# A change to a kernel

A Trainium2 kernel in raw Bass. Each change is traced through the code before it is run; then its result is given, and at the end why.

## The inputs

From the reference program:

~~~python
kernel_name = 'mk_gnn_ffn_d1_gnn_r8_6e23d5'
~~~

The reference program's inputs, by name, type and shape:

~~~text
x: float32 [6250, 256]
src: int32 [100000]
dst: int32 [100000]
edge_attr_256: float32 [100000, 256]
L0_gnn_W1: float32 [512, 256]
L0_gnn_b1: float32 [256]
L0_gnn_W2: float32 [256, 256]
L0_gnn_b2: float32 [256]
L0_gnn_W3: float32 [256, 256]
L0_gnn_b3: float32 [256]
L0_ffn_W_fx: float32 [256, 512]
L0_ffn_b_fx: float32 [512]
L0_ffn_W_x: float32 [256, 512]
L0_ffn_b_x: float32 [512]
L0_ffn_W_slice: float32 [64, 64]
L0_ffn_b_slice: float32 [64]
L0_ffn_W_q: float32 [64, 64]
L0_ffn_W_k: float32 [64, 64]
L0_ffn_W_v: float32 [64, 64]
L0_ffn_W_out: float32 [512, 256]
L0_ffn_b_out: float32 [256]
L0_ffn_temperature: float32 [1, 8, 1, 1]
~~~

## The kernel

This version passes the check below. Parts that the changes do not touch are left out, as marked.

~~~python
from contextlib import ExitStack
import concourse.bass as bass
from concourse import mybir
F32 = mybir.dt.float32
BF16 = mybir.dt.bfloat16
I32 = mybir.dt.int32
ALU = mybir.AluOpType
ACT = mybir.ActivationFunctionType
AX = mybir.AxisListType
P = 128
UNROLL = 4
WINDOW = 64
ROWS_PER_PART = 2
GROUP = P * ROWS_PER_PART
CHUNK_GROUPS = 4
CHUNK_PAIRS = CHUNK_GROUPS // 2
SUBTILES = CHUNK_GROUPS * ROWS_PER_PART
SUM_BANKS = (0, 1)
TURN_BANKS = (2, 3, 6, 7)
EPS_LN = 1e-5
EPS_NORM = 1e-5
CREDIT = 16
WHOLE = 40
PAIRED = 84
def past(t, n):
    return not isinstance(t, int) or t >= n
def before(t, n):
    return not isinstance(t, int) or t < n
def sums_ahead(c, groups):
    if isinstance(c, int):
        return 2 * min(c, PAIRED) + CHUNK_GROUPS * max(0, c - PAIRED)
    return c * 2 if groups == 2 else c * CHUNK_GROUPS - 2 * PAIRED
def run_chunks(eng, step, peel_front, last_trip, total, apart=False):
    for t in range(peel_front * UNROLL):
# ... lines 35 to 45 left out
    for t in range(last_trip * UNROLL, total):
        step(t, t % UNROLL, t // UNROLL, CHUNK_GROUPS)
def run_steps(eng, step, total, peel_front, loop_trips):
    first = peel_front * UNROLL
    for t in range(first):
        step(t, t % UNROLL, t // UNROLL)
    with eng.Fori(peel_front, peel_front + loop_trips) as i:
        for s in range(UNROLL):
            step(i * UNROLL + s, s, i)
    for t in range((peel_front + loop_trips) * UNROLL, total):
        step(t, t % UNROLL, t // UNROLL)
def build(nc, x, dst, edges, w1, b1, w2, b2, w3, b3, w_fx, b_fx, w_x, b_x, w_slice, b_slice,
          w_q, w_k, w_v, w_out, b_out, temperature, out):
    N, F = x.shape
    E = edges.shape[0]
    KF = F // P
    H = temperature.shape[1]
    D, G = w_slice.shape
    S = H * G
    PAIRS = S // P
    TILES = -(-N // P)
    NPAD = TILES * P
    LAST_ROWS = N - (TILES - 1) * P
    GROUPS = -(-E // GROUP)
    LAST_EDGES = E - (GROUPS - 1) * GROUP
    LAST_PARTS = LAST_EDGES // ROWS_PER_PART
    CHUNKS = -(-GROUPS // CHUNK_GROUPS)
    CHUNK_EDGES = CHUNK_GROUPS * GROUP
    FULL_CHUNKS = E // CHUNK_EDGES
    TAIL_GROUPS = GROUPS - FULL_CHUNKS * CHUNK_GROUPS
    EDGE_TRIPS = FULL_CHUNKS // UNROLL
    PAIRED_TRIPS = PAIRED // UNROLL
    FEW = CHUNKS - PAIRED
    ALL_SUMS = 2 * PAIRED + CHUNK_GROUPS * (FULL_CHUNKS - PAIRED) + TAIL_GROUPS
    WIDE = 488
    WIDES = -(-(N + WINDOW) // WIDE)
    AGG = WIDE * WIDES
    CLEAR_A = KF * AGG * 5 // 8
    SCALE = float(D) ** -0.5
    assert F == KF * P and P == 2 * G and D == G and S == 512 and AGG >= N + WINDOW
    assert LAST_EDGES % ROWS_PER_PART == 0 and 2 * EDGE_TRIPS == TILES - 1
    MLP_CHUNKS = (TILES - 1) // 4
    with ExitStack() as ctx:
        def sb(name, shape, dt=F32):
            return ctx.enter_context(nc.sbuf_tensor(name, shape, dt))
        def sem(name):
            return ctx.enter_context(nc.semaphore(name))
        x_sb = sb("x_sb", [P, TILES, F])
        big = sb("big", [P, KF * AGG + KF * NPAD])
        agg = big[:, 0:KF * AGG].rearrange("p (h n) -> p h n", h=KF)
        h1x = big[:, KF * AGG:].rearrange("p (h n) -> p h n", h=KF)
        sw_t = big[:, 0:PAIRS * NPAD].rearrange("p (j n) -> p j n", j=PAIRS)
        tmp = big[:, KF * AGG:]
        rel_one, rel_two, rel_few = [tmp[:, 1024 * n:1024 * (n + 1)] for n in (1, 2, 3)]
        dst_one, dst_two, dst_few = [tmp[:, 2872 + 1024 * n:2872 + 1024 * (n + 1)].bitcast(I32) for n in (1, 2, 7)]
        ring_mem = sb("ring_mem", [P, UNROLL * CHUNK_GROUPS * ROWS_PER_PART * F])
        ring = ring_mem[:, :].rearrange("p (s g k f) -> p s g k f", s=UNROLL, g=CHUNK_GROUPS, k=ROWS_PER_PART)
        ring8 = ring_mem[:, :].rearrange("p (s t f) -> p s t f", s=UNROLL, t=SUBTILES)
        def part(start, size):
            return ring_mem[:, start:start + size]
        h1_t = part(0, 1024).rearrange("p (m n) -> p m n", m=KF)
        h2_t = part(1024, 1024).rearrange("p (m n) -> p m n", m=KF)
        wfx_sb = part(2048, 1024).rearrange("p (k n) -> p k n", k=KF)
        wout_sb = part(3072, 1024).rearrange("p (j n) -> p j n", j=PAIRS)
# ... lines 110 to 114 left out
        sw_sum = part(4864, 512)
        soft = part(5376, 2048).rearrange("p (b n) -> p b n", b=UNROLL)
        xn_t = part(7424, 512).rearrange("p (b k n) -> p b k n", b=2, k=KF)
        b3_bc = sw_sum[:, 0:F]
# ... lines 119 to 129 left out
        v_blk = part(6400, 512).rearrange("p (j n) -> p j n", j=PAIRS)
        att = part(6912, 512)
        a_blk = part(7424, 512).rearrange("p (j n) -> p j n", j=PAIRS)
        stage = soft
        o_sb = h1_t.rearrange("p m n -> p (m n)").rearrange("p (b f) -> p b f", b=UNROLL)
        side = sb("side", [P, 3072])
        hot = side[:, 0:UNROLL * SUBTILES * WINDOW].rearrange("p (b t n) -> p b t n", b=UNROLL, t=SUBTILES)
        win_sb = side[:, 2048:3072].rearrange("p (b n) -> p b n", b=2)
        wc = side[:, 0:1024].rearrange("p (k n) -> p k n", k=KF)
        c_bc = side[:, 1024:1536]
        w1b_sb = side[:, 1536:2048].rearrange("p (k n) -> p k n", k=KF)
        m_blk = side[:, 2048:3072].rearrange("p (j n) -> p j n", j=PAIRS)
        w2_sb = part(5376, 512).rearrange("p (k n) -> p k n", k=KF)
        w3_sb = part(5888, 512).rearrange("p (k n) -> p k n", k=KF)
        xn = sb("xn", [P, UNROLL, F])
        xo = xn
        vw = xn[:, :, :]
        ln_t = sb("ln_t", [P, KF, 2 * P])
        w1a_sb = sb("w1a_sb", [P, KF, F])
        wx = [part(4096, 512), part(7424, 512)]
        wx_t = part(6400, 1024).rearrange("p (k j n) -> p k j n", k=KF, j=PAIRS)
        bx_rep = side[:, 2048:2560].rearrange("p (j n) -> p j n", j=PAIRS)
        fold_mem = part(7936, 256)
        blk_s = fold_mem[:, 0:128]
        bx_col = fold_mem[:, 128:132]
        bsl_bc = fold_mem[:, 132:196]
        temp_bc = fold_mem[:, 196:204]
        inv_temp = fold_mem[:, 204:212]
        ident = sb("ident", [P, P])
        ones = sb("ones", [P, 1])
        iota_w = sb("iota_w", [P, WINDOW])
# ... lines 161 to 193 left out
        ps = ctx.enter_context(nc.psum_tensor("ps", [P, 8, 512], F32))
# ... lines 195 to 249 left out
        xn2_ready = sem("xn2_ready")
        tp_ready = sem("tp_ready")
        xn_t_ready = sem("xn_t_ready")
        logits_ready = sem("logits_ready")
        biased = sem("biased")
        max_ready = sem("max_ready")
        shifted = sem("shifted")
        exp_ready = sem("exp_ready")
        total_ready = sem("total_ready")
        recip_ready = sem("recip_ready")
        sw_ready = sem("sw_ready")
        xn_used = sem("xn_used")
        sw_tp = sem("sw_tp")
        sw_t_ready = sem("sw_t_ready")
        sw_summed = sem("sw_summed")
        att_v = sem("att_v")
        att_a = sem("att_a")
        att_t = sem("att_t")
        att_p = sem("att_p")
        att_clear = sem("att_clear")
        staged = sem("staged")
        xo_ready = sem("xo_ready")
        y_psum = sem("y_psum")
        y_ready = sem("y_ready")
        y_out = [sem(f"y_out{q}") for q in range(2)]
        block = ctx.enter_context(nc.Block())
        def tiles_of(t0, n):
            return x_sb[:, bass.ds(t0, n), :]
        @block.sync
        def _(sp):
            def chunk_rows(c, groups):
                rows = edges[bass.ds(c * CHUNK_EDGES, CHUNK_EDGES), :]
                return rows.rearrange("(g p k) f -> p g (k f)", g=groups, p=P) if groups > 1 else rows.rearrange(
                    "(p k) f -> p (k f)", p=P)
            def slot(s, groups):
                to = ring8[:, s].rearrange("p t f -> p (t f)")
                return to.rearrange("p (g x) -> p g x", g=groups) if groups > 1 else to
            sp.dma_start(dst_one[0:WHOLE, :], dst[0:WHOLE * CHUNK_EDGES].rearrange("(c e) -> c e", e=CHUNK_EDGES)
                         ).then_inc(dst0_in, 16)
            def rest_of_dst():
                sp.wait_ge(dst_clear, 1)
                sp.dma_start(dst_two[0:PAIRED - WHOLE, :], dst[WHOLE * CHUNK_EDGES:PAIRED * CHUNK_EDGES].rearrange(
                    "(c e) -> c e", e=CHUNK_EDGES)).then_inc(dst_in, 16)
                sp.dma_start(dst_few[0:FEW - 1, :], dst[PAIRED * CHUNK_EDGES:FULL_CHUNKS * CHUNK_EDGES].rearrange(
                    "(c e) -> c e", e=CHUNK_EDGES)).then_inc(dst_in, 16)
                row = dst.rearrange("(a e) -> a e", a=1)
                tail = E - FULL_CHUNKS * CHUNK_EDGES
                sp.dma_start(dst_few[FEW - 1:FEW, 0:tail], row[:, E - tail:E]).then_inc(dst_in, 16)
                sp.dma_start(dst_few[FEW - 1:FEW, tail:TAIL_GROUPS * GROUP],
                             row[:, E - (TAIL_GROUPS * GROUP - tail):E]).then_inc(dst_in, 16)
            def chunk(c, s, i, groups):
                if past(c, UNROLL):
                    sp.wait_ge(win_psum, c - UNROLL + 1)
                if before(c, FULL_CHUNKS):
# ... lines 304 to 341 left out
            def reload(c, groups):
                sp.wait_ge(gen_group, c + 1)
                sp.dma_start(slot(0, groups), chunk_rows(c, groups)).then_inc(gen_e_in, 16)
                ids = dst[bass.ds(c * CHUNK_EDGES, CHUNK_EDGES)]
                if groups > 1:
                    sp.dma_start(g_dst.rearrange("p (g k) -> p g k", g=groups),
                                 ids.rearrange("(g p k) -> p g k", g=groups, p=P)).then_inc(gen_d_in, 16)
                else:
                    sp.dma_start(g_dst, ids.rearrange("(p k) -> p k", p=P)).then_inc(gen_d_in, 16)
# ... lines 351 to 373 left out
            sp.wait_ge(win_psum, CHUNKS)
            sp.wait_ge(fold_t, 1)
            sp.dma_start(wfx_sb, w_fx.rearrange("(k p) n -> p k n", p=P)).then_inc(late_in, 16)
            sp.dma_start(wout_sb, w_out.rearrange("(j p) n -> p j n", p=P)).then_inc(late_in, 16)
            sp.dma_start(bout_bc, b_out.rearrange("(a n) -> a n", a=1).broadcast_to([P, F])).then_inc(late_in, 16)
            bfx = b_fx.rearrange("(j h c) -> h j c", h=2, c=D)
            for hh in range(2):
                sp.dma_start(bfx_bc[hh * G:(hh + 1) * G], bfx[hh:hh + 1].broadcast_to([G, PAIRS, D])
                             ).then_inc(late_in, 16)
                sp.dma_start(wv2_sb[0:D, hh * D:(hh + 1) * D], w_v).then_inc(late_in, 16)
            sp.dma_start(wq_sb[0:D, :], w_q).then_inc(late_in, 16)
            sp.dma_start(wk_sb[0:D, :], w_k).then_inc(late_in, 16)
            def store(t, s, i):
                if s % 2 == 1:
                    sp.wait_ge(y_ready, t + 1)
                    sp.dma_start(out[bass.ds((t - 1) * P, 2 * P), :].rearrange("(t p) f -> p t f", p=P),
                                 o_sb[:, s - 1:s + 1, :]).then_inc(y_out[s // 2], 16)
                elif isinstance(t, int) and t == TILES - 1:
                    sp.wait_ge(y_ready, TILES)
                    sp.dma_start(out[t * P:N, :], o_sb[0:LAST_ROWS, s, :]).then_inc(y_out[0], 16)
            run_steps(sp, store, TILES, 0, MLP_CHUNKS)
            sp.wait_ge(y_out[0], 16 * (MLP_CHUNKS + 1))
            sp.wait_ge(y_out[1], 16 * MLP_CHUNKS)
        @block.gpsimd
        def _(pool):
            pool.memset(zero[:, :], 0.0).then_inc(agg_clear, 1)
            pool.memset(dst_few[0:FEW, TAIL_GROUPS * GROUP:CHUNK_EDGES], 0).then_inc(dst_clear, 1)
            pool.memset(ident[:, :], 0.0).then_inc(consts, 1)
            pool.wait_ge(consts, 1)
            pool.affine_select(out=ident[:, :], in_=ident[:, :], compare_op=ALU.not_equal, fill=1.0, base=0,
                               pattern=[[-1, P]], channel_multiplier=1).then_inc(consts, 1)
            pool.iota(iota_w[:, :], [[1, WINDOW]], base=0, channel_multiplier=0,
# ... lines 406 to 413 left out
            pool.wait_ge(hot_ready, 1)
            pool.memset(big[:, CLEAR_A:KF * AGG], 0.0).then_inc(agg_clear, 1)
            pool.wait_ge(consts, 7)
            def rstd(mv, dest, n, ready, tiles_ready, step_sem, done, count):
                pool.wait_ge(ready, tiles_ready)
                pool.tensor_tensor(var_e[:, 0:n], mv, eps[:, 0:n], ALU.add).then_inc(step_sem, 1)
                pool.wait_ge(step_sem, count)
                pool.tensor_tensor(dest, var_e[:, 0:n], half[:, 0:n], ALU.pow).then_inc(done, 1)
            def ln_pair(i, n):
                pool.wait_ge(mv1_ready, i * 2 + n)
                if past(i, 1):
                    pool.wait_ge(xn1_ready, i * 2)
                pool.tensor_tensor(var_e[:, 0:n], mv1[:, 0:n, 1], eps[:, 0:n], ALU.add)
                pool.tensor_tensor(shift1[:, 0:n], mv1[:, 0:n, 0], minus[:, 0:n], ALU.mult).then_inc(var1_ready, 1)
                pool.wait_ge(var1_ready, i + 1)
                pool.tensor_tensor(rstd1[:, 0:n], var_e[:, 0:n], half[:, 0:n], ALU.pow).then_inc(pow1_ready, 1)
                pool.wait_ge(pow1_ready, i + 1)
                pool.tensor_tensor(shift1[:, 0:n], shift1[:, 0:n], rstd1[:, 0:n], ALU.mult).then_inc(rstd1_ready, 1)
# ... lines 432 to 439 left out
            def add_b3(i, n):
                pool.tensor_tensor(tiles_of(i * 4, n), tiles_of(i * 4, n),
                                   b3_bc.unsqueeze(1).broadcast_to([P, n, F]), ALU.add).then_inc(xb3_ready, 1)
            def rstd_chunk(i, n):
                rstd(mv4[:, 0:n, 1], rstd2[:, bass.ds(i * 4, n)], n, mv2_ready, i * 4 + n, var2_ready,
                     rstd2_ready, i + 1)
            add_b3(0, 4)
            add_b3(1, 4)
            rstd_chunk(0, 4)
            with pool.Fori(1, MLP_CHUNKS - 1) as i:
                add_b3(i + 1, 4)
                pool.wait_ge(rstd2_ready, i)
                rstd_chunk(i, 4)
            add_b3(MLP_CHUNKS, 1)
            pool.wait_ge(rstd2_ready, MLP_CHUNKS - 1)
            rstd_chunk(MLP_CHUNKS - 1, 4)
            pool.wait_ge(xb3_ready, MLP_CHUNKS + 1)
            pool.memset(sw_sum, 0.0).then_inc(sw_summed, 1)
            def soft_step(t, s, i):
                if before(t, TILES):
                    pool.wait_ge(max_ready, t + 1)
                    v = soft[:, s, :].rearrange("p (h g) -> p h g", h=H)
                    pool.tensor_tensor(v, v, mx[:, s, :].unsqueeze(2).broadcast_to([P, H, G]),
                                       ALU.subtract).then_inc(shifted, 1)
                if isinstance(t, int) and t == 0:
                    pool.wait_ge(rstd2_ready, MLP_CHUNKS)
                    rstd_chunk(MLP_CHUNKS, 1)
                if past(t, 1) and before(t, TILES + 1):
                    pool.wait_ge(sw_ready, t)
                    pool.wait_ge(sw_summed, t)
                    pool.tensor_tensor(sw_sum, sw_sum, soft[:, (s - 1) % UNROLL, :], ALU.add).then_inc(sw_summed, 1)
            run_steps(pool, soft_step, TILES + 1, 1, (TILES - 1) // UNROLL - 1)
            pool.wait_ge(sw_tp, TILES)
            pool.wait_ge(sw_summed, TILES + 1)
            pool.memset(v_blk, 0.0).then_inc(att_clear, 1)
            pool.memset(a_blk, 0.0).then_inc(att_clear, 1)
            pool.wait_ge(late_in, 16 * 9)
            pool.wait_ge(att_t, 8)
            def residual(t, s, i):
                if past(t, UNROLL):
                    pool.wait_ge(y_ready, t - UNROLL + 1)
                pool.tensor_tensor(xo[:, s, :], x_sb[:, bass.ds(t, 1), :].rearrange("p a f -> p (a f)"),
                                   bout_bc, ALU.add).then_inc(xo_ready, 1)
            run_steps(pool, residual, TILES, 1, MLP_CHUNKS - 1)
        @block.scalar
        def _(act):
# ... lines 486 to 488 left out
            act.wait_ge(agg_clear, 1)
            act.activation(big[:, 0:CLEAR_A], zero[:, 0:1].broadcast_to([P, CLEAR_A]), ACT.Copy).then_inc(agg_clear, 1)
            act.wait_ge(mlp_in, 16 * 3)
            def norm_rows(i, n):
                act.wait_ge(rstd1_ready, i + 1)
                for a in range(n):
                    act.activation(xn[:, a, :], x_sb[:, bass.ds(i * 2 + a, 1), :].rearrange("p a f -> p (a f)"),
                                   ACT.Identity, bias=shift1[:, a:a + 1], scale=rstd1[:, a:a + 1]).then_inc(xn1_ready, 1)
            def copy_ln_t(i, n, bank):
                act.wait_ge(ln_tp, i + 1)
                act.activation(ln_t[:, :, 0:n * P], ps[:, bank, :].rearrange("p (k c) -> p k c", k=KF)[:, :, 0:n * P],
                               ACT.Copy).then_inc(ln_t_ready, 1)
            def copy_h1x(i, n, m, bank):
                act.wait_ge(h1x_psum, i * 2 + (m + 1))
                act.activation(h1x[:, m, bass.ds(i * 2 * P, n * P)], ps[:, bank, m * 256:m * 256 + n * P],
                               ACT.Identity, bias=b1_sb[:, m:m + 1]).then_inc(h1x_ready, 1)
            def evacuate(c, s, i, groups):
                cols = groups // 2 * F
                act.wait_ge(win_psum, c + 1)
                act.activation(win_sb[:, s % 2, 0:cols], ps[:, SUM_BANKS[s % 2], 0:cols], ACT.Copy).then_inc(win_ready, 1)
                if past(c, UNROLL):
                    if s == 0:
                        norm_rows(i - 1, 2)
                    elif s == 1:
                        copy_ln_t(i - 1, 2, 4)
                    elif s == 3:
                        copy_h1x(i - 1, 2, 0, 5)
                        copy_h1x(i - 1, 2, 1, 4)
# ... lines 517 to 521 left out
            for k in range(KF):
                act.activation(wx_t[:, k].rearrange("p j n -> p (j n)"), ps[:, k, :], ACT.Copy).then_inc(wx_ready, 1)
            copy_ln_t(EDGE_TRIPS, 1, 7)
            copy_h1x(EDGE_TRIPS, 1, 0, 5)
            copy_h1x(EDGE_TRIPS, 1, 1, 6)
            def relus(i, cols, halves):
                act.wait_ge(h1_sum, i + 1)
                act.activation(h1_t[:, :, 0:cols], h1_t[:, :, 0:cols], ACT.Relu).then_inc(h1_ready, 1)
                act.wait_ge(l2_psum, i + 1)
                for m in range(KF):
                    act.activation(h2_t[:, m, 0:cols], halves[m], ACT.Relu,
                                   bias=b2_sb[:, m:m + 1]).then_inc(h2_ready, 1)
            with act.Fori(0, MLP_CHUNKS) as i:
                relus(i, 4 * P, [ps[:, 2 + m, :] for m in range(KF)])
            def copy_xn_t(t, b):
                act.wait_ge(tp_ready, t + 1)
                act.activation(xn_t[:, b], ps[:, 2 + b, 0:2 * P].rearrange("p (k n) -> p k n", k=KF),
                               ACT.Copy).then_inc(xn_t_ready, 1)
            def soft_step(t, s, i):
                if past(t, 3):
                    act.wait_ge(sw_tp, t - 2)
                    act.activation(sw_t[:, :, bass.ds((t - 3) * P, P)],
                                   ps[:, 6 + (s - 3) % 2, :].rearrange("p (j n) -> p j n", j=PAIRS),
                                   ACT.Copy).then_inc(sw_t_ready, 1)
                if before(t, TILES - 1):
                    if past(t, 1):
                        act.wait_ge(logits_ready, t)
                    copy_xn_t(t + 1, (s + 1) % 2)
                if before(t, TILES):
                    act.wait_ge(shifted, t + 1)
                    act.activation(soft[:, s, :], soft[:, s, :], ACT.Exp).then_inc(exp_ready, 1)
            copy_xn_t(0, 0)
            relus(MLP_CHUNKS, P, [ps[:, 3, m * P:(m + 1) * P] for m in range(KF)])
            run_steps(act, soft_step, TILES + 3, 2, (TILES - 1) // UNROLL - 2)
            act.wait_ge(sw_tp, TILES)
            act.activation(s_t[:, 1, :], ps[:, 5, :], ACT.Copy).then_inc(att_a, 1)
            act.wait_ge(att_clear, 2)
            act.wait_ge(att_p, 1)
            act.activation(q_t[0:D, :], ps[0:D, 0, :], ACT.Copy, scale=SCALE).then_inc(att_a, 1)
            act.wait_ge(att_v, 13)
            act.activation(att[0:G, :], att[0:G, :], ACT.Exp).then_inc(att_a, 1)
            act.wait_ge(att_t, 5)
            act.activation(vw, ps[:, 4:6, :].rearrange("p b (j f) -> p (b j) f", f=F), ACT.Copy).then_inc(att_a, 1)
            act.wait_ge(att_t, 6)
            act.activation(a_blk[G:2 * G, :, G:2 * G], ps[G:2 * G, 6, 0:PAIRS * G].rearrange("p (j g) -> p j g", j=PAIRS),
                           ACT.Copy).then_inc(att_a, 1)
            def stage_step(t, s, i):
                if not past(t, UNROLL):
                    return
                if past(t, 2 * UNROLL):
                    act.wait_ge(y_psum, t - UNROLL + 1)
                act.activation(stage[:, s, :].rearrange("p (j n) -> p j n", j=PAIRS),
                               sw_t[:, :, bass.ds(t * P, P)], ACT.Copy).then_inc(staged, 1)
            act.wait_ge(att_t, 8)
            run_steps(act, stage_step, TILES, 2, MLP_CHUNKS - 2)
        @block.vector
        def _(dve):
            done = [0]
            def then(ins):
                ins.then_inc(prep_v, 1)
                done[0] += 1
                return done[0]
            def one_hot(c, b):
                where = rel[:, bass.ds(c, 1), :].rearrange("p c t -> p (c t)")
                shape = [P, SUBTILES, WINDOW]
                dve.tensor_tensor(hot[:, b], iota_w[:, :].unsqueeze(1).broadcast_to(shape),
                                  where.unsqueeze(2).broadcast_to(shape), ALU.is_equal).then_inc(hot_ready, 1)
            def relative(rows, base, ids, to):
                n = base.shape[1]
                of = ids[0:rows, :].rearrange("c (g e) -> c g e", g=n)
                dve.wait_ge(prep_v, then(dve.tensor_reduce(base, of, AX.X, ALU.min)))
                dve.wait_ge(prep_v, then(dve.tensor_scalar(base, base, 0.0, float(N), ALU.max, ALU.min)))
                for g in range(n):
                    made = then(dve.tensor_scalar(to[0:rows, :].rearrange("c (g e) -> c g e", g=n)[:, g, :], of[:, g, :],
                                                  base[:, g:g + 1], None, ALU.subtract))
                return made
            def into_table(c0, n, bank):
                return then(dve.tensor_copy(rel[:, c0:c0 + n, :],
                                            ps[:, bank, 0:SUBTILES * n].rearrange("p (t c) -> p c t", c=n)))
            dve.wait_ge(dst0_in, 16)
# ... lines 602 to 615 left out
            def rest_of_table():
                dve.wait_ge(prep_t, 2)
                into_table(WHOLE, PAIRED - WHOLE, 4)
                into_table(PAIRED, FEW, 5)
                then(dve.tensor_copy(base_i[0:1, 2 * WHOLE:2 * PAIRED].rearrange("a (c g) -> a c g", g=2),
                                     ps[0:1, 5, 128:128 + 2 * (PAIRED - WHOLE)].rearrange("a (g c) -> a c g", g=2)))
                made = then(dve.tensor_copy(
                    base_i[0:1, 2 * PAIRED:2 * PAIRED + CHUNK_GROUPS * FEW].rearrange("a (c g) -> a c g", g=CHUNK_GROUPS),
                    ps[0:1, 5, 256:256 + CHUNK_GROUPS * FEW].rearrange("a (g c) -> a c g", g=CHUNK_GROUPS)))
                dve.wait_ge(prep_v, made)
                then(dve.tensor_reduce(far_one[:, :], rel[:, :, :].rearrange("p c t -> p (c t)"), AX.X, ALU.max))
            far_reg = []
            def far_flag():
                dve.wait_ge(prep_t, 3)
                dve.wait_ge(prep_v, then(dve.tensor_reduce(far_col[0:1, 0:1], ps[0:1, 5, 0:P], AX.X, ALU.max)))
                dve.wait_ge(prep_v, then(dve.tensor_scalar(far_i[0:1, 0:1], far_col[0:1, 0:1], float(WINDOW), None,
                                                           ALU.is_ge)))
                far_reg.append(dve.value_load(far_i[0:1, 0:1], min_val=0, max_val=1))
            base_regs = [dve.alloc_register(f"base{n}") for n in range(UNROLL * CHUNK_GROUPS)]
            base_of = [None] * len(base_regs)
            def norm_stats(i, a):
                dve.bn_stats(bn6[:, a, :], x_sb[:, bass.ds(i * 2 + a, 1), :].rearrange("p a f -> p (a f)")
                             ).then_inc(bn_done, 1)
            def norm_sums(i, n):
                dve.wait_ge(bn_done, i * 2 + n)
                dve.tensor_copy(carrier[:, :], bn6[:, 0, 0:1])
                for a in range(n):
                    dve.bn_aggr(mv1[:, a, :], bn6[:, a, :]).then_inc(mv1_ready, 1)
# ... lines 644 to 675 left out
            with dve.If(far_reg[0] > 0):
# ... lines 677 to 683 left out
                PER_CHUNK = 3 + 2 * WIDES
                def far_chunk(c, steps):
                    ahead = c * PER_CHUNK + 8
                    dve.wait_ge(gen_d_in, c * 16 + (16 if len(steps[1]) == UNROLL else 32))
                    dve.tensor_copy(g_abs, g_dst).then_inc(gen_v, 1)
                    dve.tensor_scalar(g_cov, rel[:, bass.ds(c, 1), :].rearrange("p c t -> p (c t)"),
# ... lines 690 to 710 left out
            def add_h1(i, cols, bank=0):
                dve.wait_ge(l1_psum, i + 1)
                dve.tensor_tensor(h1_t[:, :, 0:cols], ps[:, bank:bank + 2, 0:cols], h1x[:, :, bass.ds(i * 4 * P, cols)],
                                  ALU.add).then_inc(h1_sum, 1)
            def residual(i, n):
# ... lines 716 to 731 left out
                dve.wait_ge(mv2_ready, i * 4 + n)
                dve.tensor_copy(mean2[:, bass.ds(i * 4, n)], mv4[:, 0:n, 0]).then_inc(mean2_ready, 1)
            def heads(v):
                return v.rearrange("p (h g) -> p h g", h=H)
            folded = [0]
            def fold_step(ins):
                ins.then_inc(fold_v, 1)
                folded[0] += 1
                return folded[0]
# ... lines 741 to 758 left out
            residual(1, 4)
            with dve.Fori(2, MLP_CHUNKS - 1) as i:
                add_h1(i + 1, 4 * P)
                residual(i, 4)
            dve.wait_ge(h1x_ready, 2 * (EDGE_TRIPS + 1))
            add_h1(MLP_CHUNKS, P)
            def normalise(t, s):
                if past(t, UNROLL):
                    dve.wait_ge(xn_used, t - UNROLL + 1)
                dve.tensor_scalar(xn[:, s, :], x_sb[:, bass.ds(t, 1), :].rearrange("p a f -> p (a f)"),
                                  mean2[:, bass.ds(t, 1)], rstd2[:, bass.ds(t, 1)], ALU.subtract, ALU.mult
                                  ).then_inc(xn2_ready, 1)
            def soft_step(t, s, i):
                if isinstance(t, int) and t == 1:
                    residual(MLP_CHUNKS, 1)
                if isinstance(t, int) and t == 3:
                    dve.wait_ge(rstd2_ready, MLP_CHUNKS + 1)
                if past(t, 1) and before(t, TILES - 1):
                    normalise(t + 1, (s + 1) % UNROLL)
                if before(t, TILES):
                    dve.wait_ge(logits_ready, t + 1)
                    if past(t, UNROLL):
                        dve.wait_ge(sw_tp, t - UNROLL + 1)
                        dve.wait_ge(sw_summed, t - UNROLL + 2)
                    dve.tensor_tensor(soft[:, s, :], ps[:, s % 2, :], c_bc, ALU.add).then_inc(biased, 1)
                    dve.wait_ge(biased, t + 1)
                    dve.tensor_reduce(mx[:, s, :], heads(soft[:, s, :]), AX.X, ALU.max).then_inc(max_ready, 1)
                if past(t, 1):
                    r = (s - 1) % UNROLL
                    dve.wait_ge(exp_ready, t)
                    dve.tensor_reduce(sm[:, r, :], heads(soft[:, r, :]), AX.X, ALU.add).then_inc(total_ready, 1)
                    dve.wait_ge(total_ready, t)
                    dve.reciprocal(rc[:, r, :], sm[:, r, :]).then_inc(recip_ready, 1)
                    dve.wait_ge(recip_ready, t)
                    if isinstance(t, int) and t == TILES:
                        dve.tensor_scalar(rc[:, r, :], rc[:, r, :], row_ok[:, 0:1], None, ALU.mult).then_inc(recip_ready, 1)
                        dve.wait_ge(recip_ready, t + 1)
                    dve.tensor_tensor(heads(soft[:, r, :]), heads(soft[:, r, :]),
                                      rc[:, r, :].unsqueeze(2).broadcast_to([P, H, G]), ALU.mult).then_inc(sw_ready, 1)
            dve.wait_ge(rstd2_ready, MLP_CHUNKS - 1)
            dve.wait_ge(fold_t, 3)
            normalise(0, 0)
            normalise(1, 1)
            residual(MLP_CHUNKS - 1, 4)
            dve.wait_ge(fold_v, 7)
            run_steps(dve, soft_step, TILES + 1, 1, (TILES - 1) // UNROLL - 1)
            n_att = [0]
            def att_step(ins):
                ins.then_inc(att_v, 1)
                n_att[0] += 1
                return n_att[0]
            dve.wait_ge(sw_tp, TILES)
            att_step(dve.tensor_copy(s_t[:, 0, :], ps[:, 4, :]))
            dve.wait_ge(att_t, 1)
            dve.wait_ge(late_in, 16 * 9)
            n = att_step(dve.tensor_copy(norm, ps[:, 0, 0:PAIRS]))
            dve.wait_ge(att_v, n)
            att_step(dve.tensor_scalar(rnorm, norm, EPS_NORM, None, ALU.add))
            n = att_step(dve.tensor_tensor(nb, bfx_bc, norm.unsqueeze(2).broadcast_to([P, PAIRS, D]), ALU.mult))
            dve.wait_ge(att_v, n)
            n = att_step(dve.reciprocal(rnorm, rnorm))
            dve.wait_ge(att_t, 2)
            tp = ps[:, 1, :].rearrange("p (j c) -> p j c", j=PAIRS)
            for hh in range(2):
                rows = slice(hh * G, (hh + 1) * G)
                n = att_step(dve.tensor_tensor(tok[rows], tp[rows, :, hh * D:(hh + 1) * D], nb[rows], ALU.add))
            dve.wait_ge(att_v, n)
            att_step(dve.tensor_tensor(tok, tok, rnorm.unsqueeze(2).broadcast_to([P, PAIRS, D]), ALU.mult))
# ... lines 827 to 833 left out
            for hh in range(2):
                rows = slice(hh * D, (hh + 1) * D)
                n_v = att_step(dve.tensor_copy(v_blk[rows, :, hh * G:(hh + 1) * G], vp[rows, :, hh * G:(hh + 1) * G]))
            dve.wait_ge(att_t, 4)
            at3 = att[0:G, :].rearrange("p (h g) -> p h g", h=H)
            sp3 = ps[0:G, 2, :].rearrange("p (h g) -> p h g", h=H)
            dve.tensor_reduce(att_mx[0:G, :], sp3, AX.X, ALU.max).then_inc(biased, 1)
            dve.wait_ge(biased, TILES + 1)
            att_step(dve.tensor_tensor(at3, sp3, att_mx[0:G, :].unsqueeze(2).broadcast_to([G, H, G]), ALU.subtract))
            dve.wait_ge(att_a, 3)
            n = att_step(dve.tensor_reduce(att_sm[0:G, :], at3, AX.X, ALU.add))
            dve.wait_ge(att_v, n)
            for hh in range(2):
                att_step(dve.reciprocal(att_rc[hh * G:(hh + 1) * G, :],
                                        att_sm[0:G, :].rearrange("p (j h) -> p h j", h=2)[:, hh, :]))
            dve.wait_ge(att_t, 6)
            att_step(dve.tensor_copy(a_blk[0:G, :, 0:G],
                                     ps[0:G, 6, 0:PAIRS * G].rearrange("p (j g) -> p j g", j=PAIRS)))
            for b in range(2):
                dve.wait_ge(att_t, 7 + b)
                if b == 0:
                    dve.wait_ge(att_v, 16)
                att_step(dve.tensor_tensor(m_blk[:, 2 * b:2 * b + 2, :], ps[:, 4 + b, :].rearrange("p (j f) -> p j f", f=F),
                                           att_rc[:, 2 * b:2 * b + 2].unsqueeze(2).broadcast_to([P, 2, F]), ALU.mult))
            def finish(t, s, i):
                dve.wait_ge(y_psum, t + 1)
                dve.wait_ge(xo_ready, t + 1)
                if past(t, UNROLL):
                    dve.wait_ge(y_out[s // 2], i * 16)
                dve.tensor_tensor(o_sb[:, s, :], ps[:, s, 0:F], xo[:, s, :], ALU.add).then_inc(y_ready, 1)
            run_steps(dve, finish, TILES, 1, MLP_CHUNKS - 1)
        @block.tensor
        def _(pe):
            mm = nc.tensor.matmul
            tr = nc.tensor.transpose
            pe.wait_ge(consts, 7)
            def keep_busy(times, blocks, bank):
                for _ in range(times):
                    mm(ps[:, bank, 0:blocks * P].rearrange("p (a n) -> p a n", n=P), lhsT=ident[:, :],
                       rhs=ident[:, :].unsqueeze(1).broadcast_to([P, blocks, P]), start=True, stop=True)
            def into_columns(rows, groups, of, bank):
                by_tile = of[0:rows, :].rearrange("c (g p k) -> c g k p", g=groups, p=P)
                for t in range(SUBTILES):
                    per = SUBTILES // groups
                    last = tr(ps[:, bank, t * rows:(t + 1) * rows], by_tile[:, t // per, t % per, :],
                              ident[0:rows, 0:rows])
                return last
            def base_row(rows, base, bank, col):
                for g in range(base.shape[1]):
                    tr(ps[0:1, bank, col + g * rows:col + (g + 1) * rows], base[:, g:g + 1], ident[0:rows, 0:rows])
            def rest_of_table():
                pe.wait_ge(prep_v, 15)
                base_row(PAIRED - WHOLE, base_two, 5, 128)
                base_row(FEW, base_few, 5, 256)
                into_columns(PAIRED - WHOLE, 2, rel_two, 4)
                into_columns(FEW, CHUNK_GROUPS, rel_few, 5).then_inc(prep_t, 1)
            def far_row():
                tr(ps[0:1, 5, 0:P], far_one[:, 0:1], ident[:, :]).then_inc(prep_t, 1)
            keep_busy(2, 4, 3)
            pe.wait_ge(prep_v, 3)
# ... lines 894 to 896 left out
            def window_sums(c, s, i, groups):
                pe.wait_ge(hot_ready, c + 1)
                pe.wait_ge(edge_in[s], i * 16 + (16 if before(c, FULL_CHUNKS) else 32))
                per = SUBTILES // groups
                present = groups if before(c, FULL_CHUNKS) else TAIL_GROUPS
# ... lines 902 to 914 left out
            def turn(c, s, groups):
                pe.wait_ge(win_ready, c + 1)
                behind = sums_ahead(c - 3, groups) if past(c, 3) else -2 * (3 - c)
                pe.wait_ge(groups_added, behind + CREDIT)
                for pair in range(groups // 2):
                    for h in range(KF):
                        cols = slice(pair * F + h * P, pair * F + (h + 1) * P)
                        last = tr(ps[:, TURN_BANKS[s], cols], win_sb[:, s % 2, cols], ident[:, :])
                last.then_inc(sums_ready, 1)
# ... lines 924 to 947 left out
            def ln_transposes(i, n, bank=4):
                pe.wait_ge(xn1_ready, i * 2 + n)
                for a in range(n):
                    for k in range(KF):
                        last = tr(ps[:, bank, k * 256 + a * P:k * 256 + (a + 1) * P], xn[:, a, k * P:(k + 1) * P],
                                  ident[:, :])
                last.then_inc(ln_tp, 1)
            def first_layer_x(i, n, m, bank=5):
                if m == 0:
                    pe.wait_ge(ln_t_ready, i + 1)
                for k in range(KF):
                    last = mm(ps[:, bank, m * 256:m * 256 + n * P], lhsT=w1a_sb[:, k, m * P:(m + 1) * P],
                              rhs=ln_t[:, k, 0:n * P], start=(k == 0), stop=(k == KF - 1))
                last.then_inc(h1x_psum, 1)
# ... lines 962 to 964 left out
            def fold_transposes():
                pe.wait_ge(fold_in, 16 * 7)
                pe.wait_ge(win_ready, CHUNKS)
                for k in range(KF):
                    for j in range(PAIRS):
                        last = tr(ps[:, k, j * P:(j + 1) * P], wx[k][:, j * P:(j + 1) * P], ident[:, :])
                last.then_inc(fold_t, 1)
# ... lines 972 to 974 left out
            def far_chunk(c, steps):
                for half_of, tiles in enumerate(steps):
                    parts = P if len(tiles) == UNROLL else LAST_PARTS
                    pe.wait_ge(gen_e_in, c * 16 + (16 if len(steps[1]) == UNROLL else 32))
                    for w in range(WIDES):
                        made = half_of * WIDES * UNROLL + (w + 1) * len(tiles)
# ... lines 981 to 993 left out
            def layer1(i, cols, bank=0):
                for m in range(KF):
                    for k in range(KF):
                        last = mm(ps[:, bank + m, 0:cols], lhsT=w1b_sb[:, k, m * P:(m + 1) * P],
                                  rhs=agg[:, k, bass.ds(i * 4 * P, cols)], start=(k == 0), stop=(k == KF - 1))
                last.then_inc(l1_psum, 1)
            def layer2(i, cols, halves):
                pe.wait_ge(h1_ready, i + 1)
                for m in range(KF):
                    for k in range(KF):
                        last = mm(halves[m], lhsT=w2_sb[:, k, m * P:(m + 1) * P],
                                  rhs=h1_t[:, k, 0:cols], start=(k == 0), stop=(k == KF - 1))
                last.then_inc(l2_psum, 1)
            def layer3(i, n):
                pe.wait_ge(h2_ready, i * 2 + 2)
                if past(i, 1):
                    pe.wait_ge(x2_ready, i)
                for a in range(n):
                    for k in range(KF):
                        last = mm(ps[:, 4 + a // 2, (a % 2) * F:(a % 2 + 1) * F],
                                  lhsT=h2_t[:, k, a * P:(a + 1) * P], rhs=w3_sb[:, k, :],
                                  start=(k == 0), stop=(k == KF - 1))
                last.then_inc(l3_psum, 1)
# ... lines 1017 to 1038 left out
            with pe.Fori(2, MLP_CHUNKS - 1) as i:
                layer2(i, 4 * P, l2_banks)
                layer1(i + 1, 4 * P)
                layer3(i, 4)
            layer2(MLP_CHUNKS - 1, 4 * P, l2_banks)
            layer1(MLP_CHUNKS, P)
            layer3(MLP_CHUNKS - 1, 4)
            def tp_rows(t, s):
                pe.wait_ge(xn2_ready, t + 1)
                for k in range(KF):
                    last = tr(ps[:, 2 + s % 2, k * P:(k + 1) * P], xn[:, s, k * P:(k + 1) * P], ident[:, :])
                last.then_inc(tp_ready, 1)
            def soft_step(t, s, i):
                r = (s - 3) % UNROLL
                if past(t, 3):
                    pe.wait_ge(sw_ready, t - 2)
                    for k in range(KF):
                        last = mm(ps[:, 4 + k, :], lhsT=xn[:, r, k * P:(k + 1) * P], rhs=soft[:, r, :],
                                  start=isinstance(t, int) and t == 3, stop=isinstance(t, int) and t == TILES + 2)
                    last.then_inc(xn_used, 1)
                if before(t, TILES):
                    pe.wait_ge(xn_t_ready, t + 1)
                    if past(t, 2):
                        pe.wait_ge(biased, t - 1)
                    for k in range(KF):
                        last = mm(ps[:, s % 2, :], lhsT=xn_t[:, s % 2, k, :], rhs=wc[:, k, :],
                                  start=(k == 0), stop=(k == KF - 1))
                    last.then_inc(logits_ready, 1)
                if isinstance(t, int) and t == 0:
                    layer3(MLP_CHUNKS, 1)
                if past(t, 3):
                    if past(t, 5):
                        pe.wait_ge(sw_t_ready, t - 4)
                    for j in range(PAIRS):
                        last = tr(ps[:, 6 + (s - 3) % 2, j * P:(j + 1) * P], soft[:, r, j * P:(j + 1) * P], ident[:, :])
                    last.then_inc(sw_tp, 1)
                if before(t, TILES - 1):
                    tp_rows(t + 1, (s + 1) % UNROLL)
            tp_rows(0, 0)
            layer2(MLP_CHUNKS, P, [ps[:, 3, m * P:(m + 1) * P] for m in range(KF)])
            pe.wait_ge(fold_v, 7)
            run_steps(pe, soft_step, TILES + 3, 2, (TILES - 1) // UNROLL - 2)
            pe.wait_ge(sw_summed, TILES + 1)
            for j in range(PAIRS):
                last = mm(ps[:, 0, j:j + 1], lhsT=sw_sum[:, j * P:(j + 1) * P], rhs=ones[:, 0:1], start=True, stop=True)
            last.then_inc(att_t, 1)
            pe.wait_ge(att_v, 1)
            pe.wait_ge(att_a, 1)
# ... lines 1087 to 1093 left out
            for j in range(PAIRS):
                last = tr(ps[0:D, 2, j * P:(j + 1) * P], tok[:, j, :], ident[:, :])
            last.then_inc(att_t, 1)
            keep_busy(2, 2, 7)
# ... lines 1098 to 1114 left out
            for j in range(PAIRS):
                last = tr(ps[:, 6, j * G:(j + 1) * G], att[0:G, j * P:(j + 1) * P], ident[0:G, 0:G])
            last.then_inc(att_t, 1)
            keep_busy(1, 2, 7)
            pe.wait_ge(att_a, 5)
            pe.wait_ge(att_v, 17)
            for j in range(PAIRS):
                last = mm(ps[:, 4 + j // 2, (j % 2) * F:(j % 2 + 1) * F], lhsT=a_blk[:, j, :], rhs=vw[:, j, :],
                          start=True, stop=True)
                if j % 2 == 1:
                    last.then_inc(att_t, 1)
            def project(t, s, i):
                if past(t, UNROLL):
                    pe.wait_ge(staged, t - UNROLL + 1)
                    pe.wait_ge(y_ready, t - UNROLL + 1)
                for j in range(PAIRS):
                    if isinstance(t, int) and t == 0 and j % 2 == 0:
                        pe.wait_ge(att_v, 18 + j // 2)
                    rows = stage[:, s, j * P:(j + 1) * P] if past(t, UNROLL) else sw_t[:, j, t * P:(t + 1) * P]
                    last = mm(ps[:, s, 0:F], lhsT=rows, rhs=m_blk[:, j, :],
                              start=(j == 0), stop=(j == PAIRS - 1))
                last.then_inc(y_psum, 1)
            run_steps(pe, project, TILES, 1, MLP_CHUNKS - 1)
_INS = ['x', 'dst', 'edge_attr_256', 'L0_gnn_W1', 'L0_gnn_b1', 'L0_gnn_W2', 'L0_gnn_b2', 'L0_gnn_W3', 'L0_gnn_b3',
        'L0_ffn_W_fx', 'L0_ffn_b_fx', 'L0_ffn_W_x', 'L0_ffn_b_x', 'L0_ffn_W_slice', 'L0_ffn_b_slice',
        'L0_ffn_W_q', 'L0_ffn_W_k', 'L0_ffn_W_v', 'L0_ffn_W_out', 'L0_ffn_b_out', 'L0_ffn_temperature']
def kernel(**inputs):
    import numpy as np
    import concourse.bacc as bacc
    from concourse.bass_utils import run_bass_kernel_spmd as run
    nc = bacc.Bacc("TRN2", target_bir_lowering=False, num_devices=1)
    arrays = {f"{n}_in": np.ascontiguousarray(inputs[n]) for n in _INS}
    args = [nc.dram_tensor(n, a.shape, mybir.dt.from_np(a.dtype), kind="ExternalInput").ap()
            for n, a in arrays.items()]
    out = nc.dram_tensor("result", inputs['x'].shape, F32, kind="ExternalOutput").ap()
    build(nc, *args, out)
    return run(nc, [arrays], core_ids=[0]).results[0]["result"]
~~~

## The check

Each version is built for the chip and then run in the instruction-level simulator with its race detector on. The run must end, and the outputs must be finite and agree with the reference within bounds. A version can fail by a data race, a semaphore race, a deadlock, NaN or inf, wrong values, a read of memory that it has not written, or a refusal by the build. The simulator fills memory that was never written with NaN and refuses most reads of bytes that still belong to an earlier tile.

## Change 1, to the kernel above

~~~diff
--- before.py
+++ after.py
@@ -4,6 +4,7 @@
 F32 = mybir.dt.float32
 BF16 = mybir.dt.bfloat16
 I32 = mybir.dt.int32
+U16 = mybir.dt.uint16
 ALU = mybir.AluOpType
 ACT = mybir.ActivationFunctionType
 AX = mybir.AxisListType
@@ -94,7 +95,7 @@
         big = sb("big", [P, KF * AGG + KF * NPAD])
         agg = big[:, 0:KF * AGG].rearrange("p (h n) -> p h n", h=KF)
         h1x = big[:, KF * AGG:].rearrange("p (h n) -> p h n", h=KF)
-        sw_t = big[:, 0:PAIRS * NPAD].rearrange("p (j n) -> p j n", j=PAIRS)
+        sw_t = big[:, 0:PAIRS * NPAD].bitcast(U16).rearrange("p (t h n) -> p t h n", t=TILES, h=2)
         tmp = big[:, KF * AGG:]
         rel_one, rel_two, rel_few = [tmp[:, 1024 * n:1024 * (n + 1)] for n in (1, 2, 3)]
         dst_one, dst_two, dst_few = [tmp[:, 2872 + 1024 * n:2872 + 1024 * (n + 1)].bitcast(I32) for n in (1, 2, 7)]
@@ -139,6 +140,8 @@
         c_bc = side[:, 1024:1536]
         w1b_sb = side[:, 1536:2048].rearrange("p (k n) -> p k n", k=KF)
         m_blk = side[:, 2048:3072].rearrange("p (j n) -> p j n", j=PAIRS)
+        halves = side[:, 2048:3072].bitcast(U16).rearrange("p (b h n) -> p b h n", b=2, h=2)
+        early = side[:, 0:2048].rearrange("p (b n) -> p b n", b=UNROLL)
         w2_sb = part(5376, 512).rearrange("p (k n) -> p k n", k=KF)
         w3_sb = part(5888, 512).rearrange("p (k n) -> p k n", k=KF)
         xn = sb("xn", [P, UNROLL, F])
@@ -259,8 +262,8 @@
         recip_ready = sem("recip_ready")
         sw_ready = sem("sw_ready")
         xn_used = sem("xn_used")
-        sw_tp = sem("sw_tp")
-        sw_t_ready = sem("sw_t_ready")
+        split_ready = sem("split_ready")
+        turned = sem("turned")
         sw_summed = sem("sw_summed")
         att_v = sem("att_v")
         att_a = sem("att_a")
@@ -273,6 +276,8 @@
         y_ready = sem("y_ready")
         y_out = [sem(f"y_out{q}") for q in range(2)]
         block = ctx.enter_context(nc.Block())
+        def words(v):
+            return v.bitcast(U16).rearrange("p (n h) -> p h n", h=2)
         def tiles_of(t0, n):
             return x_sb[:, bass.ds(t0, n), :]
         @block.sync
@@ -383,6 +388,11 @@
                 sp.dma_start(wv2_sb[0:D, hh * D:(hh + 1) * D], w_v).then_inc(late_in, 16)
             sp.dma_start(wq_sb[0:D, :], w_q).then_inc(late_in, 16)
             sp.dma_start(wk_sb[0:D, :], w_k).then_inc(late_in, 16)
+            def turn_tile(t, s, i):
+                sp.wait_ge(split_ready, t + 1)
+                sp.dma_start_transpose(sw_t[:, bass.ds(t, 1), :, :].rearrange("p t h (j n) -> p (t h j) n", n=P),
+                                       halves[:, s % 2].rearrange("p h n -> p (h n)")).then_inc(turned, 16)
+            run_steps(sp, turn_tile, TILES, 1, MLP_CHUNKS - 1)
             def store(t, s, i):
                 if s % 2 == 1:
                     sp.wait_ge(y_ready, t + 1)
@@ -469,7 +479,8 @@
                     pool.wait_ge(sw_summed, t)
                     pool.tensor_tensor(sw_sum, sw_sum, soft[:, (s - 1) % UNROLL, :], ALU.add).then_inc(sw_summed, 1)
             run_steps(pool, soft_step, TILES + 1, 1, (TILES - 1) // UNROLL - 1)
-            pool.wait_ge(sw_tp, TILES)
+            pool.wait_ge(xn_used, TILES)
+            pool.wait_ge(split_ready, TILES)
             pool.wait_ge(sw_summed, TILES + 1)
             pool.memset(v_blk, 0.0).then_inc(att_clear, 1)
             pool.memset(a_blk, 0.0).then_inc(att_clear, 1)
@@ -538,11 +549,11 @@
                 act.activation(xn_t[:, b], ps[:, 2 + b, 0:2 * P].rearrange("p (k n) -> p k n", k=KF),
                                ACT.Copy).then_inc(xn_t_ready, 1)
             def soft_step(t, s, i):
-                if past(t, 3):
-                    act.wait_ge(sw_tp, t - 2)
-                    act.activation(sw_t[:, :, bass.ds((t - 3) * P, P)],
-                                   ps[:, 6 + (s - 3) % 2, :].rearrange("p (j n) -> p j n", j=PAIRS),
-                                   ACT.Copy).then_inc(sw_t_ready, 1)
+                if past(t, 2):
+                    act.wait_ge(sw_ready, t - 1)
+                    if past(t, 4):
+                        act.wait_ge(turned, (t - 3) * 16)
+                    act.activation(halves[:, s % 2], words(soft[:, (s - 2) % UNROLL, :]), ACT.Copy).then_inc(split_ready, 1)
                 if before(t, TILES - 1):
                     if past(t, 1):
                         act.wait_ge(logits_ready, t)
@@ -552,12 +563,20 @@
                     act.activation(soft[:, s, :], soft[:, s, :], ACT.Exp).then_inc(exp_ready, 1)
             copy_xn_t(0, 0)
             relus(MLP_CHUNKS, P, [ps[:, 3, m * P:(m + 1) * P] for m in range(KF)])
-            run_steps(act, soft_step, TILES + 3, 2, (TILES - 1) // UNROLL - 2)
-            act.wait_ge(sw_tp, TILES)
+            run_steps(act, soft_step, TILES + 2, 2, (TILES - 1) // UNROLL - 2)
+            def merge_early(t):
+                act.activation(words(early[:, t, :]), sw_t[:, t], ACT.Copy).then_inc(staged, 1)
+            act.wait_ge(xn_used, TILES)
             act.activation(s_t[:, 1, :], ps[:, 5, :], ACT.Copy).then_inc(att_a, 1)
+            act.wait_ge(turned, 16 * TILES)
+            act.wait_ge(biased, TILES)
+            merge_early(0)
+            merge_early(1)
             act.wait_ge(att_clear, 2)
             act.wait_ge(att_p, 1)
             act.activation(q_t[0:D, :], ps[0:D, 0, :], ACT.Copy, scale=SCALE).then_inc(att_a, 1)
+            merge_early(2)
+            merge_early(3)
             act.wait_ge(att_v, 13)
             act.activation(att[0:G, :], att[0:G, :], ACT.Exp).then_inc(att_a, 1)
             act.wait_ge(att_t, 5)
@@ -570,8 +589,8 @@
                     return
                 if past(t, 2 * UNROLL):
                     act.wait_ge(y_psum, t - UNROLL + 1)
-                act.activation(stage[:, s, :].rearrange("p (j n) -> p j n", j=PAIRS),
-                               sw_t[:, :, bass.ds(t * P, P)], ACT.Copy).then_inc(staged, 1)
+                act.activation(words(stage[:, s, :]), sw_t[:, bass.ds(t, 1)].rearrange("p t h n -> p (t h) n"),
+                               ACT.Copy).then_inc(staged, 1)
             act.wait_ge(att_t, 8)
             run_steps(act, stage_step, TILES, 2, MLP_CHUNKS - 2)
         @block.vector
@@ -778,7 +797,8 @@
                 if before(t, TILES):
                     dve.wait_ge(logits_ready, t + 1)
                     if past(t, UNROLL):
-                        dve.wait_ge(sw_tp, t - UNROLL + 1)
+                        dve.wait_ge(split_ready, t - UNROLL + 1)
+                        dve.wait_ge(xn_used, t - UNROLL + 1)
                         dve.wait_ge(sw_summed, t - UNROLL + 2)
                     dve.tensor_tensor(soft[:, s, :], ps[:, s % 2, :], c_bc, ALU.add).then_inc(biased, 1)
                     dve.wait_ge(biased, t + 1)
@@ -807,7 +827,7 @@
                 ins.then_inc(att_v, 1)
                 n_att[0] += 1
                 return n_att[0]
-            dve.wait_ge(sw_tp, TILES)
+            dve.wait_ge(xn_used, TILES)
             att_step(dve.tensor_copy(s_t[:, 0, :], ps[:, 4, :]))
             dve.wait_ge(att_t, 1)
             dve.wait_ge(late_in, 16 * 9)
@@ -853,6 +873,7 @@
                 dve.wait_ge(att_t, 7 + b)
                 if b == 0:
                     dve.wait_ge(att_v, 16)
+                    dve.wait_ge(turned, 16 * TILES)
                 att_step(dve.tensor_tensor(m_blk[:, 2 * b:2 * b + 2, :], ps[:, 4 + b, :].rearrange("p (j f) -> p j f", f=F),
                                            att_rc[:, 2 * b:2 * b + 2].unsqueeze(2).broadcast_to([P, 2, F]), ALU.mult))
             def finish(t, s, i):
@@ -1066,12 +1087,6 @@
                     last.then_inc(logits_ready, 1)
                 if isinstance(t, int) and t == 0:
                     layer3(MLP_CHUNKS, 1)
-                if past(t, 3):
-                    if past(t, 5):
-                        pe.wait_ge(sw_t_ready, t - 4)
-                    for j in range(PAIRS):
-                        last = tr(ps[:, 6 + (s - 3) % 2, j * P:(j + 1) * P], soft[:, r, j * P:(j + 1) * P], ident[:, :])
-                    last.then_inc(sw_tp, 1)
                 if before(t, TILES - 1):
                     tp_rows(t + 1, (s + 1) % UNROLL)
             tp_rows(0, 0)
@@ -1124,13 +1139,13 @@
                 if j % 2 == 1:
                     last.then_inc(att_t, 1)
             def project(t, s, i):
+                pe.wait_ge(staged, t + 1)
                 if past(t, UNROLL):
-                    pe.wait_ge(staged, t - UNROLL + 1)
                     pe.wait_ge(y_ready, t - UNROLL + 1)
                 for j in range(PAIRS):
                     if isinstance(t, int) and t == 0 and j % 2 == 0:
                         pe.wait_ge(att_v, 18 + j // 2)
-                    rows = stage[:, s, j * P:(j + 1) * P] if past(t, UNROLL) else sw_t[:, j, t * P:(t + 1) * P]
+                    rows = (stage if past(t, UNROLL) else early)[:, s, j * P:(j + 1) * P]
                     last = mm(ps[:, s, 0:F], lhsT=rows, rhs=m_blk[:, j, :],
                               start=(j == 0), stop=(j == PAIRS - 1))
                 last.then_inc(y_psum, 1)
~~~

### Trace

1. Diff hunks in order.
- Adds `U16`.
- `sw_t` becomes a U16 view of `big[:, 0:PAIRS*NPAD]`, shaped [P, TILES, 2, 512].
- `halves` is U16 over `side[:, 2048:3072]`, shaped [P, 2, 2, 512]. `early` is F32 over `side[:, 0:2048]`, shaped [P, 4, 512].
- Semaphores `sw_tp` and `sw_t_ready` become `split_ready` and `turned`.
- `words` adds a low/high view.
- SP gains `turn_tile`, a DMA transpose from `halves` to `sw_t`, incrementing `turned` by 16.
- Pool's tail waits on `xn_used` and `split_ready`.
- ACT `soft_step` splits `soft` into `halves`; its total falls to TILES+2. `merge_early` fills `early`; `stage_step` merges U16 into `stage`.
- DVE waits for `soft` slot reuse, `s_t` and `m_blk` change.
- PE loses the four transposes through banks 6 and 7. `project` waits on `staged` for every t and reads `early` or `stage`.

2. Sizes. S=512 and P=128 give PAIRS=4. `sw_t` has 4*NPAD*2 = 1024*TILES U16 elements, which is TILES*2*512. `halves` is 1024 words, or 2048 U16 elements, which is 2*2*512. `early` is 2048 words, which is 4*512. The views add no storage.

3. Are the split and merge legal and exact? `words(soft[:, slot, :])` is [P, 2, 512] with element step 2, and `halves[:, s % 2]` is [P, 2, 512]. Both are in SBUF at 2-byte alignment. ACT computes in fp32, and an integer up to 65535 survives a Copy exactly. The merge writes both halves of every word, so the original fp32 bits are rebuilt. The narrow-write rule concerns PSUM, and these outputs are SBUF.

4. Transpose layout. The input is [128, 1024] and the output is [128, 8, 128] of 2-byte elements. It runs from SP, writes SBUF, has 128 partitions and does no accumulation. The Trainium skill requires HWDGE, an SBUF destination, a 2-byte dtype, partitions in multiples of 16 and 32-byte alignment. A tile begins every 2048 bytes and a `halves` slot every 2048 bytes. Its dtype row names bf16 and fp16; uint16 has the same width, while builder acceptance of this type and the run-time tile index is not shown. With block transposes, `sw_t[p,t,h,j*128+n]` is `halves[n,h,j*128+p]`. After the merge, `early[p, j*128+n]` is `soft[n, j*128+p]`, the `lhsT` that `project` needs.

5. Does writing `sw_t` tile 0 destroy live `agg` or `h1x`? `turn_tile(0)` waits for `split_ready` 1. ACT waited for `sw_ready` 1, and DVE reaches that after `add_h1(MLP_CHUNKS, P)`, which waited for `l1_psum` MLP_CHUNKS+1. `relus(MLP_CHUNKS, ...)` also waits for `h1_sum`. Both old readers have finished. The same chain covers later tiles.

6. `soft` reuse. At DVE t=4, slot 0 held tile 0. `split_ready` 1 means ACT read it. `xn_used` 1 means PE did the `s_t` sum on it. `sw_summed` 2 means the memset and tile 0's add completed. For a middle t=20 the waits are 17, 17 and 18, covering tile 16. At t=TILES-1 they cover tile TILES-5. Removing `sw_tp` opens no hole, because its PE read is gone too.

7. `halves` reuse. ACT at step t splits tile t-2 into slot t%2. At t=2 it writes slot 0, at t=3 slot 1. At t=4 it rewrites slot 0 and first executes `act.wait_ge(turned, (t - 3) * 16)`, value 16. The intended meaning is that transpose 0 has read slot 0.

8. Can another increment meet that wait? SP does `sp.wait_ge(split_ready, t + 1)` and issues the transpose with `.then_inc(turned, 16)`. Split 0 occurs at ACT t=2 and releases transpose 0. Split 1 occurs at ACT t=3 with no `turned` wait, releasing transpose 1. SP has no wait on `turned` between them. Both can be in flight when ACT reaches 16 at t=4. The Trainium skill's DMA page says up to 16 engines finish independently and warns that two in-flight DMAs sharing a semaphore can satisfy a wait with a mixture of their increments. Nine engine increments from transpose 0 and seven from transpose 1 already make 16. Transpose 0 may then still be reading `halves` slot 0.

9. Does a middle trip close it? At ACT t=20 the wait is 272, meant to say tiles 0 to 16 completed. Split of tile 17 happened at t=19 after a wait of 256, meant to finish tiles 0 to 15. Tile 16's transpose was released at t=18 and tile 17's at t=19, so tiles 16 and 17 can again overlap. At the last step t=TILES+1 the wait is 16*(TILES-2), with tiles TILES-3 and TILES-2 potentially in flight. Queue order does not help: that page states that completion is not FIFO per issuing engine. The two slots are separate but the count is shared. The suspicion stands as a semaphore race with a possible overwrite behind it.

10. Final transpose consumers. ACT and DVE wait for `turned` 16*TILES. No later transpose can contribute, so that total requires all TILES transposes. This closes `sw_t` merging and the `m_blk` overlay on `halves`.

11. `early` overlay. Slots 0 and 1 cover `wc`; `xn_used` TILES follows the last logits matmul. Slot 2 covers `c_bc`; `biased` TILES closes its last read. Slot 3 covers `w1b_sb`, last used by `layer1(MLP_CHUNKS, P)`. No overwrite is found.

12. Progress and `stage`. Early merges increment `staged` to 4, and tiles 4 onward bring it to t+1. `project(0)` waits for 1 and `project(4)` for 5. ACT at t=8 waits for `y_psum` 5, closing slot 0's prior read. Splits release SP, and SP has no reverse wait on later ACT work, so no cycle appears. Pool's `split_ready` TILES protects `v_blk` over a `soft` slot.

13. `s_t` is written by DVE after `xn_used` TILES without a `split_ready` wait. Its placement is in left-out lines 119 to 129, so an overlap with `soft` is undetermined and carries no verdict.

14. The layout, overlays and totals close. The first demonstrated fault is the intermediate `turned` wait at ACT t=4, which increments from transposes 0 and 1 can jointly meet. A possible data race follows from it, but the ambiguous wait comes first. The forecast is a semaphore race, with residual doubt over how the detector treats transposes from one queue and whether the builder accepts the dynamic transpose.

Verdict before the run: it fails with a semaphore race (chance of passing: 17 in 100).

### Result

The version failed with a semaphore race.

~~~text
SemaphoreRace: Activation (I-965) waits for semaphore $171 turned >= 16, which can be met by SP (I-398) (incremented it to 16) and also by SP (I-400) (incremented it to 32): on hardware the wait may pass after either.
~~~

## Trying a fix

Step 8 found this fault: I-398 and I-400 are transposes 0 and 1 from `turn_tile`, raising `turned` to 16 and 32, and the wait for 16 is ACT's at t=4. A repair needs one count per `halves` slot; both final waits must then cover both counts.

~~~diff
--- before.py
+++ after.py
@@ -264,5 +264,5 @@
         xn_used = sem("xn_used")
         split_ready = sem("split_ready")
-        turned = sem("turned")
+        turned = [sem(f"turned{q}") for q in range(2)]
         sw_summed = sem("sw_summed")
         att_v = sem("att_v")
@@ -392,5 +392,5 @@
                 sp.wait_ge(split_ready, t + 1)
                 sp.dma_start_transpose(sw_t[:, bass.ds(t, 1), :, :].rearrange("p t h (j n) -> p (t h j) n", n=P),
-                                       halves[:, s % 2].rearrange("p h n -> p (h n)")).then_inc(turned, 16)
+                                       halves[:, s % 2].rearrange("p h n -> p (h n)")).then_inc(turned[s % 2], 16)
             run_steps(sp, turn_tile, TILES, 1, MLP_CHUNKS - 1)
             def store(t, s, i):
@@ -553,5 +553,5 @@
                     act.wait_ge(sw_ready, t - 1)
                     if past(t, 4):
-                        act.wait_ge(turned, (t - 3) * 16)
+                        act.wait_ge(turned[s % 2], i * 32 + (s // 2 - 1) * 16)
                     act.activation(halves[:, s % 2], words(soft[:, (s - 2) % UNROLL, :]), ACT.Copy).then_inc(split_ready, 1)
                 if before(t, TILES - 1):
@@ -569,5 +569,6 @@
             act.wait_ge(xn_used, TILES)
             act.activation(s_t[:, 1, :], ps[:, 5, :], ACT.Copy).then_inc(att_a, 1)
-            act.wait_ge(turned, 16 * TILES)
+            act.wait_ge(turned[0], 16 * ((TILES + 1) // 2))
+            act.wait_ge(turned[1], 16 * (TILES // 2))
             act.wait_ge(biased, TILES)
             merge_early(0)
@@ -874,5 +875,6 @@
                 if b == 0:
                     dve.wait_ge(att_v, 16)
-                    dve.wait_ge(turned, 16 * TILES)
+                    dve.wait_ge(turned[0], 16 * ((TILES + 1) // 2))
+                    dve.wait_ge(turned[1], 16 * (TILES // 2))
                 att_step(dve.tensor_tensor(m_blk[:, 2 * b:2 * b + 2, :], ps[:, 4 + b, :].rearrange("p (j f) -> p j f", f=F),
                                            att_rc[:, 2 * b:2 * b + 2].unsqueeze(2).broadcast_to([P, 2, F]), ALU.mult))
~~~

At ACT step t the new wait counts t//2 - 1 transposes of one parity, the last being tile t-4. The next of that parity, tile t-2, needs the split behind the wait, so it cannot contribute. The totals for even and odd tiles sum to TILES. One more semaphore is used. The transpose layout and DVE's writes into left-out placements after `xn_used` remain unproved, and could show as wrong values or a data race. Chance of passing: 77 in 100.

The patched version passed the check.

The run confirms that a count for each `halves` slot removes the race, and that the forecast's doubts about the layout and DVE's writes led to no failure; it was not run on a chip. This cures the fault: transposes of the two slots may still overlap, and no part of the change is given up. A count per slot is not the only repair, as the sentence before the patch has it: SP could also wait for each transpose's full count before it issues the next, which would give up that overlap. The final waits had to follow the split of the semaphore, and no run tested them alone.

## Why change 1 failed

The deciding rule is in the message and on the Trainium skill's DMA page: two DMAs in flight on one semaphore can fill a count together, and completion is not FIFO per issuing engine. Before the change, `sw_tp` rose by 1 from PE, whose matmuls and transposes complete in program order, so each count named one tile. By the DMA page a chip would be exposed too: `halves` could be overwritten while transpose 0 still reads it (not run).

The trace in hindsight. The trace's forecast was right. Steps 8 and 9 decided it and hold: 272 at t=20, 256 at t=19, and 16*(TILES-2) at the last step recount correctly. Step 13 left the place of `s_t` open; the patched version keeps that DVE wait unchanged and passed, so the check finds no race there. The residual doubt of step 14 about two transposes from one queue is settled: the checker counts them as rival increments. The doubt about the build is settled as well, since the program was built and run with the uint16 transpose at a run-time tile index. The pass also bears out the layout of step 4.

To carry over. When a change hands a double-buffered source to DMAs, check whether the next slot's DMA can be in flight at the reuse wait without being ordered after the counted ones; if so, an intermediate count on one shared semaphore does not show which slot is free. Give each slot its own semaphore, or order the next DMA after the counted ones have completed or after the wait.
